# A change to a kernel

A Trainium2 kernel in raw Bass. Each change is traced through the code before it is run; then its result is given, and at the end why.

## The inputs

The reference program's inputs, by name, type and shape:

~~~text
x: float32 [128, 32, 512]
cond_512: float32 [128, 64]
L0_cond_weights: float32 [4, 32, 32, 3]
L0_cond_biases: float32 [4, 32]
L0_cond_mod_w: float32 [4, 32, 64]
L0_cond_mod_b: float32 [4, 32]
L0_ffn_W: float32 [512, 512]
L0_ffn_bias: float32 [512]
L0_ffn_A: float32 [16, 16, 512]
L0_ffn_Bf: float32 [16, 512, 16]
L0_ffn_coeffs: float32 [16]
L0_ffn_scales: float32 [16]
L1_cond_weights: float32 [4, 32, 32, 3]
L1_cond_biases: float32 [4, 32]
L1_cond_mod_w: float32 [4, 32, 64]
L1_cond_mod_b: float32 [4, 32]
L1_ffn_W_base: float32 [512, 512]
L1_ffn_b_base: float32 [512]
L1_ffn_W_router: float32 [8, 512]
L1_ffn_lora_A: float32 [8, 16, 512]
L1_ffn_lora_B: float32 [8, 512, 16]
L2_cond_weights: float32 [4, 32, 32, 3]
L2_cond_biases: float32 [4, 32]
L2_cond_mod_w: float32 [4, 32, 64]
L2_cond_mod_b: float32 [4, 32]
L2_ffn_gate: float32 [8, 16]
L2_ffn_kernel: float32 [512, 512]
L2_ffn_bias: float32 [512]
L2_ffn_lora_A: float32 [16, 32, 512]
L2_ffn_lora_B: float32 [16, 512, 32]
L2_ffn_lora_A_shared: float32 [32, 512]
L2_ffn_lora_B_shared: float32 [512, 32]
L3_cond_weights: float32 [4, 32, 32, 3]
L3_cond_biases: float32 [4, 32]
L3_cond_mod_w: float32 [4, 32, 64]
L3_cond_mod_b: float32 [4, 32]
L3_ffn_W_up: float32 [512, 512]
L3_ffn_gate_w: float32 [4, 512]
L3_ffn_expert_bias: float32 [4]
L3_ffn_lora_A: float32 [4, 8, 512]
L3_ffn_lora_B: float32 [4, 512, 8]
~~~

## The kernel

This version passes the check below. Parts that the changes do not touch are left out, as marked.

~~~python
from contextlib import ExitStack
import numpy as np
import concourse.bass as bass
from concourse import mybir
SAMPLES, CH, LEN = 128, 32, 512
LAYERS, CONVS, TAPS, STYLE = 4, 4, 3, 64
P = 128
ROWS = P // CH
GROUP = ROWS * ROWS
GROUPS = SAMPLES // GROUP
ITERS = GROUPS // 2
KB = LEN // P
HALO = LEN + 2
E1, R1 = 8, 16
R2 = 32
E3, R3 = 4, 8
SCALE = 1.0 / float(np.sqrt(CH * TAPS ** 2))
EPS = 1e-08
Z1 = E1 * R1 + 2 * E1
Z23 = 2 * R2
LORA1_SCALE = 2.0
LOWEST = -3.0e38
F32 = mybir.dt.float32
F32R = mybir.dt.float32r
PASSES = ((0, 0), (0, 1), (1, 0))
ALU = mybir.AluOpType
ACT = mybir.ActivationFunctionType
AX = mybir.AxisListType
T_A, T_A2, T_B, T_B2, T_S = 0, CONVS, CONVS + 1, CONVS + 2, CONVS + 4
T_E = T_S + 1
KINDS = T_E + 4
GF = 2 * ROWS
RAW, TAPS_V, GHOSTS = 2 * TAPS - 1, 2 * TAPS + 2, 2
PAIRS_V = ((3, 0), (1, 1), (5, -1))
PAD = 2
ON_ACT, ON_DVE = (0, 2), (1, 3)
DOWN = (
# ... lines 38 to 40 left out
DOWN_FACTORS = (0.125, 0.375)
def product_tiles(pe, banks, keep, l):
    for s, at, first, count in (*((t, CH * t, 0, TAPS) for t in range(TAPS)),
                                (TAPS, RAW * CH, TAPS - 1, 1), (TAPS + 1, (RAW + 1) * CH, 0, 1)):
        for d in range(ROWS):
            for r in range(ROWS):
                rows, c = slice(CH * r, CH * (r + 1)), (r + d) % ROWS
                last = pe.matmul(banks[r][CH * c:CH * (c + 1), at:at + count * CH], keep["up"][rows, l, s],
                                 keep["w2s"][rows, (r + c) % ROWS, first * CH:(first + count) * CH],
                                 start=(s == 0), stop=True, skip_group_check=True)
    return last
def conv0_tiles(pe, banks, keep, l):
    for t in range(TAPS):
        for d in range(ROWS):
            for r in range(ROWS):
                rows, c = slice(CH * r, CH * (r + 1)), (r + d) % ROWS
                last = pe.matmul(banks[r][CH * c:CH * (c + 1)], keep["cw"][rows, 0, l, t],
                                 keep["xs"][rows, (r + c) % ROWS, t:t + LEN],
                                 start=(t == 0), stop=(t == TAPS - 1), skip_group_check=True)
    return last
# ... lines 61 to 64 left out
    for i, (tap, count, parity, start, length, at) in enumerate(steps):
# ... lines 66 to 74 left out
def down_tiles(pe, banks, keep, l, u):
    for t in range(TAPS):
        for d in range(ROWS):
            for h in range(2):
                rows, c = slice(2 * CH * h, 2 * CH * (h + 1)), (2 * h + d) % ROWS
                a = (2 * u + h - c) % ROWS
                last = pe.matmul(banks[2 * u + h][CH * a:CH * (a + 1)], keep["down"][rows, l, t],
                                 keep["y2"][u][rows, c, t:t + LEN],
                                 start=(t == 0), stop=(t == TAPS - 1), skip_group_check=True)
    return last
def setup_program(nc, ctx, io, keep, scratch):
    def sb(name, shape, dt=F32):
        return ctx.enter_context(nc.sbuf_tensor(name, shape, dt))
    def sem(name):
        return ctx.enter_context(nc.semaphore(name))
    LK = LAYERS * CONVS
    GR = GROUPS * ROWS
# ... lines 92 to 99 left out
    SIDES = (0, 1, 3, 2, 2)
# ... lines 101 to 106 left out
    BIASES = LAYERS * 3 * 2 * GR
# ... lines 108 to 112 left out
    DN = LAYERS * TAPS * CH
# ... lines 114 to 125 left out
    a1, b1 = flat[:, 0:KB * P].rearrange("p (k n) -> p k n", k=KB), flat[:, KB * P:KB * P + LEN]
# ... lines 127 to 137 left out
    bank_a, bank_b = keep["bank_a"], keep["bank_b"]
# ... lines 139 to 148 left out
        sem(n) for n in ("mod_done", "mod_ready", "square_ready", "var_done", "var_ready",
                         "root_ready", "chain", "a_ready", "table_ready"))
    squares, sum_ready, blocks, pads_zero, up_ready, scale_ready, down_ready = (
        sem(n) for n in ("squares", "sum_ready", "blocks", "pads_zero", "up_ready", "scale_ready", "down_ready"))
    w2_out, w0_copied = sem("w2_out"), sem("w0_copied")
    bias_w_ready, bias_v_ready, bias_done, bias_copied = (
        sem(n) for n in ("bias_w_ready", "bias_v_ready", "bias_done", "bias_copied"))
    mix_done, b0_ready, w0_done, w0_ready, w2_done, w2_ready, gm_ready = (
        sem(n) for n in ("mix_done", "b0_ready", "w0_done", "w0_ready", "w2_done", "w2_ready", "gm_ready"))
    a2_done, b2_done, a2_hi, a2_lo, b2_hi, b2_lo = (
        sem(n) for n in ("a2_done", "b2_done", "a2_hi", "a2_lo", "b2_hi", "b2_lo"))
# ... lines 160 to 170 left out
    def column(kind, r):
        return table[:, 0, 0, kind, r:r + 1]
    with nc.Block() as block:
# ... lines 174 to 209 left out
        def _(act):
# ... lines 211 to 235 left out
            def products(n):
                act.wait_ge(keep["pr_done"], n + 1)
                if n:
                    act.wait_ge(keep["wv_ready"], n)
                for r in range(ROWS):
                    a.activation(raw_v[:, r, 1:RAW + 1].rearrange("p k o -> p (k o)"), bank_a[r][:, 0:RAW * CH],
                                 ACT.Copy).then_inc(keep["raw_ready"], 1)
                    a.activation(wv[:, r, TAPS_V:].rearrange("p k o -> p (k o)"),
                                 bank_a[r][:, RAW * CH:(RAW + GHOSTS) * CH], ACT.Copy).then_inc(keep["ghosts_ready"], 1)
            def evacuate_2(u):
                scale, bank = (T_A + 2, T_A2)[u], (bank_b, bank_a)[u]
                act.wait_ge(keep["c2_done"], u + 1)
                for r in ON_ACT:
                    a.activation(y2[u][:, r, 1:LEN + 1], bank[r][:], ACT.Identity, bias=column(T_B2 + u, r),
                                 scale=column(scale, r)).then_inc(keep["y2_act"], 1)
            products(0)
            for p in range(KB):
# ... lines 253 to 258 left out
                act.wait_ge(w0_done, p + 1)
                a.activation(w0_add[:, p], bank_a[p][:], ACT.Copy).then_inc(w0_copied, 1)
            act.wait_ge(bias_done, 1)
            for i in range(2):
                a.activation(bias_2[:, 2 * i:2 * i + 2].rearrange("p l k u f -> p (l k u f)"),
                             bank_a[i][:, 0:2 * 3 * 2 * GR], ACT.Copy).then_inc(bias_copied, 1)
            act.wait_ge(table_ready, 1)
            evacuate_2(0)
# ... lines 267 to 277 left out
            for name, raw, hi, *_ in small:
                act.wait_ge(loaded[name], 16 * (len(PASSES) if name == "b3" else 1))
                a.activation(hi, raw, ACT.Copy).then_inc(small_hi, 1)
            for h in range(2):
# ... lines 282 to 285 left out
        def _(pool):
            g = nc.gpsimd
            def scaled_weights(n):
                if n:
                    pool.wait_ge(keep["pr_done"], n)
                g.tensor_tensor(w2s[:], cw[:, 2, 0].rearrange("p t o -> p (t o)").unsqueeze(1)
                                .broadcast_to((P, ROWS, TAPS * CH)),
                                table[:, 0, 0, T_A + 1, ROWS * n:ROWS * (n + 1)].unsqueeze(2)
                                .broadcast_to((P, ROWS, TAPS * CH)), ALU.mult).then_inc(keep["w2s_ready"], 1)
            def scaled_input(n):
                for b in range(ROWS):
                    pool.wait_ge(keep["x_loaded"][b], 16 * (n + 1))
                    g.tensor_tensor(xs[:, b, 1:LEN + 1], keep["x_in"][:, b],
                                    column(T_S, ROWS * n + b).broadcast_to((P, LEN)),
                                    ALU.mult).then_inc(keep["xs_ready"], 1)
            def blurred(n):
                pool.wait_ge(keep["raw_ready"], ROWS * (n + 1))
                for i, (src, dst, at) in enumerate(((raw_v, sum_v[0], 1), (sum_v[0], sum_v[1], 1), (sum_v[1], wv, 0))):
                    if i:
                        pool.wait_ge(keep["v_sums"], 2 * n + i)
                    count = RAW + 1 + i
                    ins = g.tensor_tensor(dst[:, :, at:at + count].rearrange("p r k o -> p r (k o)"),
                                          src[:, :, 0:count].rearrange("p r k o -> p r (k o)"),
                                          src[:, :, 1:count + 1].rearrange("p r k o -> p r (k o)"), ALU.add)
                    ins.then_inc(keep["v_sums"] if i < 2 else keep["wv_ready"], 1)
            pool.wait_ge(loaded["cw"], 16)
            pool.wait_ge(scale_ready, 1)
# ... lines 313 to 341 left out
        def _(dve):
            v = nc.vector
            steps = 0
            def then(ins):
                nonlocal steps
                steps += 1
                ins.then_inc(chain, 1)
                dve.wait_ge(chain, steps)
            def wide(small_, n):
                return small_.unsqueeze(2).broadcast_to((P, small_.shape[1], n))
# ... lines 352 to 370 left out
            def m(k, side):
                return mod[:, :, k, side].rearrange("p l (i c) -> p i l c", i=ITERS)
            def m_v(k, u):
                return mod_v[:, :, k, u].rearrange("p l (i c) -> p i l c", i=ITERS)
            def d(side):
                return demod[:, :, side].rearrange("p l (i c) -> p i l c", i=ITERS)
            def bias(k):
                return conv_b[:, :, k].unsqueeze(1).unsqueeze(3).broadcast_to((P, ITERS, LAYERS, GF))
            S_SIDE = 0
# ... lines 380 to 432 left out
            def blocks_of(terms):
                out, (t0, f0), *rest = terms
                out = w_dn[:, :, out]
                if not rest:
                    v.tensor_copy(out, part_dn[:, :, t0, f0]).then_inc(blocks, 1)
                    return
                (t1, f1), *rest = rest
                ins = v.tensor_tensor(out, part_dn[:, :, t0, f0], part_dn[:, :, t1, f1], ALU.add)
                for t2, f2 in rest:
                    then(ins)
                    ins = v.tensor_tensor(out, out, part_dn[:, :, t2, f2], ALU.add)
                ins.then_inc(blocks, 1)
# ... lines 445 to 464 left out
            def evacuate_2(u):
                scale, bank = (T_A + 2, T_A2)[u], (bank_b, bank_a)[u]
                dve.wait_ge(keep["c2_done"], u + 1)
                for r in ON_DVE:
                    v.tensor_scalar(y2[u][:, r, 1:LEN + 1], bank[r][:], column(scale, r), column(T_B2 + u, r),
                                    ALU.mult, ALU.add).then_inc(keep["y2_dve"], 1)
                dve.wait_ge(keep["y2_dve"], 2 * u + 2)
                dve.wait_ge(keep["y2_act"], 2 * u + 2)
                ends = y2[u][:, :, 1:LEN + 1:LEN - 1]
                v.tensor_tensor(ends, ends, table[:, 0, 0, T_E + 2 * u:T_E + 2 * u + 2, 0:ROWS]
                                .rearrange("p e r -> p r e"), ALU.add).then_inc(keep["y2_ends"], 1)
# ... lines 476 to 495 left out
        def _(pe):
# ... lines 497 to 503 left out
            for l in range(LAYERS):
                for k in range(2):
                    for g in range(ROWS):
                        last = pe.matmul(mod_v_ps[CH * g:CH * (g + 1), l, k].rearrange("p u f -> p (u f)"),
                                         mod_w[:, CONVS * l + 2 + k], cond_v[:, g].rearrange("s u f -> s (u f)"),
                                         start=True, stop=True)
            last.then_inc(mod_done, 1)
            pe.wait_ge(sum_ready, 1)
            pe.wait_ge(square_ready, 1)
            for l in range(LAYERS):
                for i, k in enumerate(SIDES):
                    out = var_last_ps[:, l] if i == 4 else var_ps[:, l, i]
                    for r in range(ROWS):
                        rows = slice(CH * r, CH * (r + 1))
                        last = pe.matmul(out[rows], sq[rows, l, k, 0], mod_sq[rows, l, i], start=True, stop=True)
            last.then_inc(var_done, 1)
            pe.wait_ge(up_ready, 1)
            pe.wait_ge(keep["w2s_ready"], 1)
            pe.wait_ge(mod_ready, 3)
            product_tiles(pe, bank_a, keep, 0).then_inc(keep["pr_done"], 1)
            pe.wait_ge(keep["xs_ready"], ROWS)
            pe.wait_ge(pads_zero, 1)
# ... lines 526 to 528 left out
            pe.wait_ge(loaded["a0"], 16)
            pe.wait_ge(keep["raw_ready"], ROWS)
            pe.wait_ge(keep["ghosts_ready"], ROWS)
            for p in range(KB):
                for kk in range(2):
                    last = pe.matmul(bank_a[p][:], a0[:, kk, p * P:(p + 1) * P], b0[:, kk], start=(kk == 0), stop=(kk == 1))
                last.then_inc(w0_done, 1)
            pe.wait_ge(bias_w_ready, 1)
            pe.wait_ge(bias_v_ready, 1)
            pe.wait_ge(w0_copied, 2)
            for l in range(LAYERS):
                for kind in range(3):
                    at = (l % 2 * 3 + kind) * 2 * GR
                    for r in range(ROWS):
                        rows = slice(CH * r, CH * (r + 1))
                        last = pe.matmul(bank_a[l // 2][rows, at:at + 2 * GR], bias_w[rows, l, r % 2, kind],
                                         bias_v[rows, l].rearrange("p u f -> p (u f)"), start=True, stop=True)
            last.then_inc(bias_done, 1)
            pe.wait_ge(keep["y0_act"], 2)
            pe.wait_ge(keep["y0_dve"], 2)
# ... lines 549 to 551 left out
            pe.wait_ge(bias_copied, 2)
            conv2_tiles(pe, bank_a, keep, 1).then_inc(keep["c2_done"], 1)
            pe.wait_ge(loaded["as2"], 16)
            pe.wait_ge(loaded["bs2"], 16)
            pe.wait_ge(keep["y2_ends"], 1)
            for p in range(KB):
                pe.matmul(w2_ps[p][:], as2[:, p * P:(p + 1) * P], bs2[:], start=True, stop=True).then_inc(w2_done, 1)
            pe.wait_ge(keep["w2s_ready"], 2)
            pe.wait_ge(keep["y2_ends"], 2)
            product_tiles(pe, bank_a, keep, 0).then_inc(keep["pr_done"], 1)
            pe.wait_ge(gm_ready, 4)
            pe.wait_ge(loaded["a2"], 16)
            pe.wait_ge(loaded["b2"], 16)
            g2 = gmat[:].rearrange("p k b r -> p k (b r)")
            for banks, raw, done, added in ((b2_ps, b2, b2_done, 2), (a2_ps, a2, a2_done, KB)):
                pe.wait_ge(w2_ready, added)
                for h in range(2):
                    for kk in range(4):
                        last = pe.matmul(banks[h][:], g2[:, kk, h * P:(h + 1) * P], raw[:, kk],
                                         start=(kk == 0), stop=(kk == 3))
                    last.then_inc(done, 1)
            pe.wait_ge(down_ready, 1)
            pe.wait_ge(keep["raw_ready"], 2 * ROWS)
            pe.wait_ge(keep["ghosts_ready"], 2 * ROWS)
            for u in range(2):
                down_tiles(pe, bank_a, keep, 0, u).then_inc(keep["dn_done"], 1)
def main_program(nc, ctx, io, keep, scratch):
    def sb(name, shape, dt=F32):
        return ctx.enter_context(nc.sbuf_tensor(name, shape, dt))
    def sem(name):
        return ctx.enter_context(nc.semaphore(name))
    x_in = keep["x_in"]
    x = [keep["x0"], sb("x1", [P, ROWS, LEN])]
    xs, y0, w2s, raw_v, sum_v, wv = (keep[n] for n in ("xs", "y0", "w2s", "raw_v", "sum_v", "wv"))
    y2, y3 = keep["y2"], keep["y3"]
    y3t = [sb(f"y3t_{part}", [P, KB, GROUP * CH], F32R) for part in ("hi", "lo")]
    z_raw = sb("z_raw", [P, GROUP * CH])
    logits = sb("logits", [P, GROUP * CH])
    z_sum = sb("z_sum", [P, ROWS, Z23])
    z = sb("z", [P, ROWS, P])
    zt = [sb(f"zt_{part}", [P, GROUP * CH], F32R) for part in ("hi", "lo")]
    lg, r_a, r_b, oh, oh2, ex = (sb(n, [P, ROWS, E1]) for n in ("lg", "r_a", "r_b", "oh", "oh2", "ex"))
    m1, m2, ix, den = (sb(n, [P, ROWS]) for n in ("m1", "m2", "ix", "den"))
    w_raw, w_sum = keep["w_raw"], keep["w_sum"]
    w = [[sb(f"w{u}_{part}", [P, KB, LEN], F32R) for part in ("hi", "lo")] for u in range(2)]
    out_tiles = [sb(f"out_tile{u}", [P, LEN]) for u in range(2)]
    ident = keep["ident"]
    bank_a, bank_b = keep["bank_a"], keep["bank_b"]
    z_ps, logit_ps = bank_b[0], bank_b[1]
    zt_ps = logit_ps
    lin_ps = [bank_b[2], bank_b[3], bank_b[0], bank_b[1]]
    x_loaded = keep["x_loaded"]
    adapters_loaded = sem("adapters_loaded")
    w_raw_loaded, w_hi, w_lo, w_kept = (sem(n) for n in ("w_raw_loaded", "w_hi", "w_lo", "w_kept"))
    eff_done, w_sum_ready = sem("eff_done"), sem("w_sum_ready")
    w_loaded = [sem(f"w_loaded{u}") for u in range(2)]
    stored = [sem(f"stored{u}") for u in range(2)]
    xs_ready, xb_ready, c2_done, dn_done = (keep[n] for n in ("xs_ready", "xb_ready", "c2_done", "dn_done"))
    tr_done = sem("tr_done")
    c0_done, pr_done, w2s_ready, v_sums, wv_ready, raw_ready, ghosts_ready, y0_act, y0_dve = (
        keep[n] for n in ("c0_done", "pr_done", "w2s_ready", "v_sums", "wv_ready", "raw_ready", "ghosts_ready",
                          "y0_act", "y0_dve"))
    y2_act, y2_dve, y2_ends = (keep[n] for n in ("y2_act", "y2_dve", "y2_ends"))
    y3_act, y3_dve = sem("y3_act"), sem("y3_dve")
    y3t_hi, y3t_ready = sem("y3t_hi"), sem("y3t_ready")
    lin_done, x_ready = sem("lin_done"), sem("x_ready")
    z_done, z_raw_ready, z_turned, exp_in, exp_done, z_ready, zt_done, zt_hi, zt_ready, rchain = (
        sem(n) for n in ("z_done", "z_raw_ready", "z_turned", "exp_in", "exp_done", "z_ready", "zt_done", "zt_hi",
                         "zt_ready", "rchain"))
    STEP = 2 * LAYERS
    PHASES = ITERS * STEP
    EFF = (1, 4)
    def layer(n):
        return n % STEP // 2
    def group(n):
        return 2 * (n // STEP) + n % 2
    def tiles(n, t):
        return ROWS * n + t
    def evacuated(n, t=2):
        return 2 * n + t
    USES = 5
    def use(n):
        return USES * (n // STEP) + (0, 1, 2 + n % 2, 4)[layer(n)]
    MADE = [u for u in range(USES * ITERS) if u < USES or u % USES in (2, 3)]
    MADE_IN = {(0, 1, STEP - 5, STEP - 3, STEP - 2)[u % USES] + STEP * (u // USES): u for u in MADE}
    def made(u, t):
        return KB * MADE.index(u) + t
    def loads(u):
        return sum(1 for v in range(USES, u + 1) if v % 2 == u % 2 and v not in MADE)
    def before(n, layers):
        return sum(1 for i in range(n) if layer(i) in layers)
    def biased(n, t):
        return ROWS * before(n, (0, 1, 2)) + t
    def column(n, kind, r):
        at = ROWS * (n % 2) + r
        return keep["tab"][:, n // STEP, layer(n), kind, at:at + 1]
    def columns(n, kind):
        at = ROWS * (n % 2)
        return keep["tab"][:, n // STEP, layer(n), kind, at:at + ROWS]
    with nc.Block() as block:
        @block.sync
        def _(sp):
            def load_x(G):
                for b in range(ROWS):
                    sp.dma_start(x_in[:, b], io["x"][G][:, b]).then_inc(x_loaded[b], 16)
            def load_adapters(it):
                for g in range(2):
                    for j, (i_a, i_b) in enumerate(PASSES):
                        rows = slice(R2 * j, R2 * (j + 1))
                        sp.dma_start(keep["a2s"][rows, g].bitcast(F32),
                                     scratch["a2"][i_a][2 * it + g]).then_inc(adapters_loaded, 16)
                        sp.dma_start(keep["b2s"][rows, g].bitcast(F32),
                                     scratch["b2"][i_b][2 * it + g]).then_inc(adapters_loaded, 16)
            def load_raw(l):
                src = scratch["w2"] if l == 2 else io["w"][:, l]
                sp.dma_start(w_raw[:], src).then_inc(w_raw_loaded, 16)
            def keep_weights(u, l):
                sp.wait_ge(w_lo, made(u, KB))
                for i in range(2):
                    sp.dma_start(scratch["w"][i, l], w[u % 2][i][:].bitcast(F32)).then_inc(w_kept, 16)
            def load_weights(u, l):
                for i in range(2):
                    sp.dma_start(w[u % 2][i][:].bitcast(F32), scratch["w"][i, l]).then_inc(w_loaded[u % 2], 16)
# ... lines 675 to 678 left out
            load_raw(1)
            for n in range(1, PHASES + 1):
                l, it = layer(n), n // STEP
                if n % STEP < 2 and n + 1 < PHASES:
                    if n % 2 == 0:
                        sp.wait_ge(xb_ready, biased(n, ROWS))
                        load_x(group(n) + 1)
                    elif group(n) + 1 < GROUPS:
                        sp.wait_ge(xb_ready, biased(n, ROWS))
                        load_x(group(n) + 1)
                if n < 2:
                    keep_weights(1, 1)
                    load_raw(2)
                if n == STEP - 3:
                    sp.wait_ge(w_sum_ready, 2 * KB)
                    load_raw(3)
# ... lines 695 to 700 left out
                if n % STEP == STEP - 1 and it + 1 < ITERS:
                    sp.wait_ge(lin_done, tiles(n - 1, 0))
                    sp.wait_ge(w_kept, 32 * 3)
                    load_weights(USES * (it + 1), 0)
                if n % STEP == 1 and 0 < it < ITERS:
                    sp.wait_ge(lin_done, tiles(n - 1, 0))
                    load_weights(USES * it + 1, 1)
                if n % STEP == STEP - 2 and 0 < it:
                    sp.wait_ge(lin_done, tiles(n - 1, 0))
                    load_weights(USES * it + 4, 3)
                m = n - 1
                if m >= 0 and layer(m) == LAYERS - 1:
                    for b in range(ROWS):
                        sp.wait_ge(x_ready, tiles(m, b + 1))
                        sp.dma_start(io["out"][group(m)][:, b], out_tiles[b % 2][:]).then_inc(stored[b % 2], 16)
            for u in range(2):
                sp.wait_ge(stored[u], 16 * GROUPS * 2)
        @block.gpsimd
        def _(pool):
            g_ = nc.gpsimd
            def scaled_weights(n):
                pool.wait_ge(pr_done, n)
                g_.tensor_tensor(w2s[:], keep["cw"][:, 2, layer(n)].rearrange("p t o -> p (t o)").unsqueeze(1)
                                 .broadcast_to((P, ROWS, TAPS * CH)),
                                 columns(n, T_A + 1).unsqueeze(2).broadcast_to((P, ROWS, TAPS * CH)),
                                 ALU.mult).then_inc(w2s_ready, 1)
            def blurred(n):
                pool.wait_ge(raw_ready, tiles(n, ROWS))
                chain_ = ((raw_v, sum_v[0], 1), (sum_v[0], sum_v[1], 1), (sum_v[1], wv, 0))
                for i, (src, dst, at) in enumerate(chain_):
                    if i:
                        pool.wait_ge(v_sums, 2 * n + i)
                    count = RAW + 1 + i
                    ins = g_.tensor_tensor(dst[:, :, at:at + count].rearrange("p r k o -> p r (k o)"),
                                           src[:, :, 0:count].rearrange("p r k o -> p r (k o)"),
                                           src[:, :, 1:count + 1].rearrange("p r k o -> p r (k o)"), ALU.add)
                    ins.then_inc(v_sums if i < 2 else wv_ready, 1)
            for n in range(1, PHASES):
                l, g = layer(n), n % 2
                src = x[g] if l else x_in
                for b in range(ROWS if n > 1 else 0):
                    if l:
                        pool.wait_ge(x_ready, tiles(n - 2, b + 1))
                    else:
                        pool.wait_ge(x_loaded[b], 16 * (group(n) + 1))
# ... lines 746 to 755 left out
                if l < LAYERS - 1:
                    for b in range(ROWS):
                        if l == 0 and n >= 2:
                            pool.wait_ge(x_ready, tiles(n - 2, b + 1))
                        nc.gpsimd.tensor_tensor(x[g][:, b], src[:, b], keep["ob"][:, l], ALU.add).then_inc(xb_ready, 1)
                if n + 1 < PHASES:
# ... lines 762 to 764 left out
        def _(act):
            a = nc.scalar
            def evacuate_0(n):
                act.wait_ge(c0_done, n + 1)
                for r in ON_ACT:
                    a.activation(y0[:, r, PAD:PAD + LEN], bank_b[r][:], ACT.Identity, bias=column(n, T_B, r), scale=column(n, T_A, r)).then_inc(y0_act, 1)
            def evacuate_2(n, u):
                scale, bank = (T_A + 2, T_A2)[u], (bank_b, bank_a)[u]
                act.wait_ge(c2_done, 2 * n + u + 1)
                for r in ON_ACT:
                    a.activation(y2[u][:, r, 1:LEN + 1], bank[r][:], ACT.Identity, bias=column(n, T_B2 + u, r), scale=column(n, scale, r)).then_inc(y2_act, 1)
            def evacuate_3(n):
                for u in range(2):
                    act.wait_ge(dn_done, 2 * n + u + 1)
                    r = ON_ACT[u]
                    a.activation(y3[:, r], bank_a[r][:], ACT.Identity, bias=keep["cb3"][:, layer(n):layer(n) + 1], scale=column(n, T_A + 3, r)).then_inc(y3_act, 1)
            def products(n):
                act.wait_ge(pr_done, n + 1)
                act.wait_ge(wv_ready, n)
                for r in range(ROWS):
                    a.activation(raw_v[:, r, 1:RAW + 1].rearrange("p k o -> p (k o)"), bank_a[r][:, 0:RAW * CH],
                                 ACT.Copy).then_inc(raw_ready, 1)
                    a.activation(wv[:, r, TAPS_V:].rearrange("p k o -> p (k o)"),
                                 bank_a[r][:, RAW * CH:(RAW + GHOSTS) * CH], ACT.Copy).then_inc(ghosts_ready, 1)
            def turned(m):
                for k in range(KB):
                    act.wait_ge(tr_done, tiles(m, k + 1))
                    a.activation(y3t[0][:, k], bank_a[k][:], ACT.Copy).then_inc(y3t_hi, 1)
            def adapter(m):
                l = layer(m)
                if l in (1, 3):
                    act.wait_ge(z_done, before(m, (1, 3)) + 1)
                if l == 1:
                    a.activation(z_raw[:], z_ps[:], ACT.Copy)
                    a.activation(logits[0:2 * E1], logit_ps[0:2 * E1], ACT.Copy).then_inc(z_raw_ready, 1)
                elif l == 3:
                    a.activation(z_raw[:], z_ps[:], ACT.Copy).then_inc(z_raw_ready, 1)
            def exponentials(m):
                if layer(m) == 1:
                    act.wait_ge(exp_in, before(m, (1,)) + 1)
                    a.activation(ex[:], r_a[:], ACT.Exp).then_inc(exp_done, 1)
            def adapter_turned(m):
                if layer(m) in (1, 3):
                    rows = E1 * R1 if layer(m) == 1 else len(PASSES) * E3 * R3
                    act.wait_ge(zt_done, before(m, (1, 3)) + 1)
                    a.activation(zt[0][0:rows], zt_ps[0:rows], ACT.Copy).then_inc(zt_hi, 1)
            def weights_hi(u):
                raw = w_raw
                if u % USES in (2, 3):
                    raw = w_sum
                    act.wait_ge(w_sum_ready, KB * (2 * (u // USES) + u % USES - 1))
                    act.wait_ge(lin_done, tiles(STEP * (u // USES) + 2 * (u % USES - 1), 0))
                    if u < USES:
                        act.wait_ge(w_kept, 32 * (u - 1))
                else:
                    if u:
                        act.wait_ge(w_raw_loaded, 16 * (u - (u == 4)))
                    if u == 4:
                        act.wait_ge(lin_done, tiles(STEP - 3, 0))
                for k in range(KB):
                    a.activation(w[u % 2][0][:, k], raw[:, k], ACT.Copy).then_inc(w_hi, 1)
            evacuate_3(0)
            weights_hi(0)
            for n in range(1, PHASES + 1):
                m, convolve = n - 1, n < PHASES
                if convolve:
                    evacuate_0(n)
# ... lines 832 to 836 left out
                exponentials(m)
                if n + 1 < PHASES:
                    products(n + 1)
                adapter_turned(m)
# ... lines 841 to 844 left out
        @block.vector
        def _(dve):
            v = nc.vector
            steps = 0
            def then(ins):
                nonlocal steps
                steps += 1
                ins.then_inc(rchain, 1)
                dve.wait_ge(rchain, steps)
            def evacuate_0(n):
                dve.wait_ge(c0_done, n + 1)
                for r in ON_DVE:
                    v.tensor_scalar(y0[:, r, PAD:PAD + LEN], bank_b[r][:], column(n, T_A, r), column(n, T_B, r),
                                    ALU.mult, ALU.add).then_inc(y0_dve, 1)
            def evacuate_2(n, u):
                scale, bank = (T_A + 2, T_A2)[u], (bank_b, bank_a)[u]
                dve.wait_ge(c2_done, 2 * n + u + 1)
                for r in ON_DVE:
                    v.tensor_scalar(y2[u][:, r, 1:LEN + 1], bank[r][:], column(n, scale, r), column(n, T_B2 + u, r),
                                    ALU.mult, ALU.add).then_inc(y2_dve, 1)
                dve.wait_ge(y2_dve, tiles(n, 2 * u + 2))
                dve.wait_ge(y2_act, tiles(n, 2 * u + 2))
                ends = y2[u][:, :, 1:LEN + 1:LEN - 1]
                at = ROWS * (n % 2)
                v.tensor_tensor(ends, ends, keep["tab"][:, n // STEP, layer(n), T_E + 2 * u:T_E + 2 * u + 2, at:at + ROWS]
                                .rearrange("p e r -> p r e"), ALU.add).then_inc(y2_ends, 1)
            def evacuate_3(n):
                for u in range(2):
                    dve.wait_ge(dn_done, 2 * n + u + 1)
                    r = ON_DVE[u]
                    v.tensor_scalar(y3[:, r], bank_a[r][:], column(n, T_A + 3, r), keep["cb3"][:, layer(n):layer(n) + 1],
                                    ALU.mult, ALU.add).then_inc(y3_dve, 1)
            def turned(m):
                for k in range(KB):
                    dve.wait_ge(y3t_hi, tiles(m, k + 1))
                    v.tensor_tensor(y3t[1][:, k], bank_a[k][:], y3t[0][:, k].bitcast(F32),
                                    ALU.subtract).then_inc(y3t_ready, 1)
            def residual(m, b):
                l, g = layer(m), m % 2
                dve.wait_ge(lin_done, tiles(m, b + 1))
                if l < LAYERS - 1:
                    dve.wait_ge(xb_ready, biased(m, b + 1))
                    result = x[g][:, b]
                else:
                    result = out_tiles[b % 2][:]
                    if group(m) or b >= 2:
                        dve.wait_ge(stored[b % 2], 16 * (2 * group(m) + b // 2))
                v.tensor_tensor(result, lin_ps[b][:], x[g][:, b], ALU.add).then_inc(x_ready, 1)
            def wide(small, e):
                return small[:].unsqueeze(2).broadcast_to((P, ROWS, e))
            def best(scores, e, mask, top):
                iota = keep["iota"][:, 0:e].unsqueeze(1).broadcast_to((P, ROWS, e))
                then(v.tensor_reduce(top[:], scores, AX.X, ALU.max))
                then(v.tensor_tensor(r_b[:, :, 0:e], scores, wide(top, e), ALU.is_equal))
                then(v.tensor_tensor(r_b[:, :, 0:e], r_b[:, :, 0:e], iota, ALU.mult))
                then(v.tensor_reduce(ix[:], r_b[:, :, 0:e], AX.X, ALU.min))
                then(v.tensor_tensor(mask[:, :, 0:e], wide(ix, e), iota, ALU.is_equal))
            def gated(m):
                l = layer(m)
                if l not in (1, 3):
                    return
                e, r = (E1, R1) if l == 1 else (E3, R3)
                dve.wait_ge(z_turned, before(m, (1, 3)) + 1)
                if l == 1:
                    parts = logit_ps[:].rearrange("p (t c) -> p t c", c=P)
                    then(v.tensor_copy(lg[:], parts[:, :, 0:e]))
                    then(v.tensor_tensor(lg[:], lg[:], parts[:, :, e:2 * e], ALU.add))
                else:
                    parts = z_ps[:].rearrange("p (t c) -> p t c", c=P)
                    then(v.tensor_copy(z_sum[:], parts[:, :, 0:Z23]))
                    then(v.tensor_tensor(z_sum[:], z_sum[:], parts[:, :, Z23:2 * Z23], ALU.add))
                    then(v.tensor_tensor(lg[:, :, 0:e], z_sum[:, :, e * r:e * r + e],
                                         keep["eb3"][:].unsqueeze(1).broadcast_to((P, ROWS, e)), ALU.add))
                best(lg[:, :, 0:e], e, oh, m1)
                if l == 1:
                    v.tensor_tensor(r_a[:], lg[:], wide(m1, e), ALU.subtract).then_inc(exp_in, 1)
                    then(v.scalar_tensor_tensor(out=lg[:], in0=oh[:], scalar=LOWEST, in1=lg[:],
                                                op0=ALU.mult, op1=ALU.add))
                    best(lg[:], e, oh2, m2)
# ... lines 924 to 928 left out
                    then(v.scalar_tensor_tensor(out=oh[:], in0=oh[:], scalar=LORA1_SCALE, in1=wide(den, e),
                                                op0=ALU.mult, op1=ALU.mult))
                copies = 1 if l == 1 else len(PASSES)
                for t in range(ROWS):
                    low = z_ps[:, P * t:P * t + e * r] if l == 1 else z_sum[:, t, 0:e * r]
                    ins = v.tensor_tensor(
                        z[:, t, 0:copies * e * r].rearrange("p (c e r) -> p c e r", c=copies, r=r),
# ... lines 936 to 938 left out
                ins.then_inc(z_ready, 1)
            def effective(m, half):
                if m % STEP not in EFF:
                    return
                e = 2 * (m // STEP) + EFF.index(m % STEP)
                dve.wait_ge(w_raw_loaded, 16 * (2 if m < STEP else 4))
                if e:
                    u = USES * ((e - 1) // 2) + 2 + (e - 1) % 2
                    dve.wait_ge(w_lo, made(u, KB))
                for k in (2 * half, 2 * half + 1):
                    dve.wait_ge(eff_done, KB * e + k + 1)
                    v.tensor_tensor(w_sum[:, k], bank_b[k][:], w_raw[:, k], ALU.add).then_inc(w_sum_ready, 1)
            def adapter_turned(m):
                l = layer(m)
                if l in (1, 3):
                    rows = slice(0, E1 * R1) if l == 1 else slice(2 * E3 * R3, 3 * E3 * R3)
                    dve.wait_ge(zt_hi, before(m, (1, 3)) + 1)
                    v.tensor_tensor(zt[1 if l == 1 else 0][rows], zt_ps[rows], zt[0][rows].bitcast(F32),
                                    ALU.subtract).then_inc(zt_ready, 1)
            evacuate_3(0)
            v.memset(logits[:], 0.0)
            for n in range(1, PHASES + 1):
                m, convolve = n - 1, n < PHASES
                if convolve:
                    evacuate_0(n)
                turned(m)
                plain = layer(m) in (0, 2)
                if convolve:
                    evacuate_2(n, 0)
# ... lines 968 to 983 left out
        def _(pe):
            def conv0(n):
                if n >= 2:
                    pe.wait_ge(x_ready, tiles(n - 2, ROWS))
                    if (n - 2) % STEP in EFF:
                        pe.wait_ge(w_sum_ready, summed(n - 2) + KB)
                pe.wait_ge(xs_ready, tiles(n, ROWS))
                conv0_tiles(pe, bank_b, keep, layer(n)).then_inc(c0_done, 1)
            def products(n):
                pe.wait_ge(w2s_ready, n + 1)
                pe.wait_ge(y2_ends, 2 * n)
                product_tiles(pe, bank_a, keep, layer(n)).then_inc(pr_done, 1)
            def conv2(n, u):
                if u == 0:
                    pe.wait_ge(y0_act, evacuated(n))
                    pe.wait_ge(y0_dve, evacuated(n))
                    pe.wait_ge(wv_ready, n + 1)
                    pe.wait_ge(ghosts_ready, tiles(n, ROWS))
                elif n:
                    pe.wait_ge(y3t_ready, tiles(n - 1, KB))
                conv2_tiles(pe, (bank_b, bank_a)[u], keep, u).then_inc(c2_done, 1)
            def down(n, u):
                pe.wait_ge(y2_ends, 2 * n + 2)
                if n + 1 < PHASES:
                    pe.wait_ge(raw_ready, tiles(n + 1, ROWS))
                    pe.wait_ge(ghosts_ready, tiles(n + 1, ROWS))
                down_tiles(pe, bank_a, keep, layer(n), u).then_inc(dn_done, 1)
            def turn(m):
                pe.wait_ge(y3_act, evacuated(m))
                pe.wait_ge(y3_dve, evacuated(m))
                for k in range(KB):
                    for b in range(ROWS):
                        ins = pe.transpose(bank_a[k][:, P * b:P * (b + 1)], y3[:, b, P * k:P * (k + 1)], ident[:])
                    ins.then_inc(tr_done, 1)
            def adapter(m, convolve):
                l = layer(m)
                if l not in (1, 3):
                    return
                pe.wait_ge(y3t_ready, tiles(m, KB))
                if convolve:
                    pe.wait_ge(y2_ends, 2 * (m + 1) + 1)
                else:
                    pe.wait_ge(x_ready, tiles(m - 1, ROWS))
                if l == 1:
                    for k in range(KB):
                        for i, (ai, yi) in enumerate(PASSES):
                            pe.matmul(z_ps[:], keep["a1"][ai][:, k], y3t[yi][:, k],
                                      start=(k == 0 and i == 0), stop=(k == KB - 1 and i == 2))
                ps, columns, weights_ = (logit_ps, 2 * E1, keep["r1"]) if l == 1 else (z_ps, 2 * Z23, keep["a3"])
                for k in range(KB):
                    for yi in range(2):
                        ins = pe.matmul(ps[0:columns], weights_[:, k], y3t[yi][:, k],
                                        start=(k == 0 and yi == 0), stop=(k == KB - 1 and yi == 1))
                ins.then_inc(z_done, 1)
            def effective(m, half):
                if m % STEP not in EFF:
                    return
                g = EFF.index(m % STEP)
                pe.wait_ge(adapters_loaded, 192 * (m // STEP + 1))
                if half:
                    pe.wait_ge(x_ready, tiles(m, 2))
                for k in (2 * half, 2 * half + 1):
                    pe.matmul(bank_b[k][:], keep["a2s"][:, g, P * k:P * (k + 1)], keep["b2s"][:, g],
                              start=True, stop=True).then_inc(eff_done, 1)
            def to_tokens(m):
                l = layer(m)
                if l not in (1, 3):
                    return
                pe.wait_ge(z_raw_ready, before(m, (1, 3)) + 1)
                for t in range(ROWS):
                    tokens = slice(P * t, P * (t + 1))
                    ins = pe.transpose(z_ps[:, tokens], z_raw[:, tokens], ident[:])
                    if l == 1:
                        ins = pe.transpose(logit_ps[:, tokens], logits[:, tokens], ident[:])
                ins.then_inc(z_turned, 1)
            def adapter_turn(m):
                l = layer(m)
                if l not in (1, 3):
                    return
                rows = E1 * R1 if l == 1 else len(PASSES) * E3 * R3
                pe.wait_ge(z_ready, before(m, (1, 3)) + 1)
                for t in range(ROWS):
                    ins = pe.transpose(zt_ps[0:rows, P * t:P * (t + 1)], z[:, t, 0:rows], ident[:])
                ins.then_inc(zt_done, 1)
            def base(m, b):
                l = layer(m)
                for k in range(KB):
                    for i, (yi, wi) in enumerate(PASSES):
                        ins = pe.matmul(lin_ps[b][:], y3t[yi][:, k, P * b:P * (b + 1)], w[use(m) % 2][wi][:, k],
                                        start=(k == 0 and i == 0), stop=(k == KB - 1 and i == 2 and l in (0, 2)))
                if l in (0, 2):
                    ins.then_inc(lin_done, 1)
            def adapted(m, b):
                l = layer(m)
                if l not in (1, 3):
                    return
                tokens = slice(P * b, P * (b + 1))
                if l == 1:
                    for i, (zi, bi) in enumerate(PASSES):
                        ins = pe.matmul(lin_ps[b][:], zt[zi][:, tokens], keep["b1"][bi][:], start=False, stop=(i == 2))
                else:
                    ins = pe.matmul(lin_ps[b][:], zt[0][0:len(PASSES) * E3 * R3, tokens], keep["b3s"][:],
                                    start=False, stop=True)
                ins.then_inc(lin_done, 1)
            def weights(m, convolve):
                if convolve:
                    pe.wait_ge(y2_ends, 2 * (m + 1) + 1)
                u = use(m)
                if u in MADE:
                    pe.wait_ge(w_lo, made(u, KB))
                else:
                    pe.wait_ge(w_loaded[u % 2], 32 * loads(u))
            def linear_back(m):
                adapter_turn(m)
                base(m, 2)
                pe.wait_ge(zt_ready, before(m, (1, 3)) + 1)
                for b in range(3):
                    adapted(m, b)
                base(m, 3)
                adapted(m, 3)
            def summed(m):
                return KB * (2 * (m // STEP) + EFF.index(m % STEP))
            for n in range(1, PHASES + 1):
                m, convolve = n - 1, n < PHASES
                adapts = layer(m) in (1, 3)
                if convolve:
                    conv0(n)
                turn(m)
                if convolve:
                    conv2(n, 0)
                    conv2(n, 1)
                if adapts:
                    adapter(m, convolve)
                pe.wait_ge(y3t_ready, tiles(m, KB))
                weights(m, convolve)
                base(m, 0)
                effective(m, 0)
                if adapts:
                    to_tokens(m)
                    base(m, 1)
                if n + 1 < PHASES:
                    products(n + 1)
                if adapts:
                    linear_back(m)
                else:
                    base(m, 1)
                    if m % STEP in EFF:
                        pe.wait_ge(w_sum_ready, summed(m) + 2)
                    base(m, 2)
                    base(m, 3)
                    effective(m, 1)
                if convolve:
                    down(n, 0)
                    down(n, 1)
def build(nc, io):
    with ExitStack() as ctx:
        def sb(name, shape, dt=F32):
            return ctx.enter_context(nc.sbuf_tensor(name, shape, dt))
        def pair(name, shape):
            return [sb(f"{name}_{part}", shape, F32R) for part in ("hi", "lo")]
        def ksem(name):
            return ctx.enter_context(nc.semaphore(name))
        keep = {
            **{n: ksem(n) for n in ("xs_ready", "c0_done", "pr_done", "w2s_ready", "v_sums", "wv_ready", "raw_ready",
                                    "ghosts_ready", "y0_act", "y0_dve", "c2_done", "dn_done", "xb_ready",
                                    "y2_act", "y2_dve", "y2_ends")},
            "a2_out": [ksem(f"a2_out{i}") for i in range(4)],
            "bank_a": [ctx.enter_context(nc.psum_tensor(f"bank_a{r}", [P, LEN], F32)) for r in range(ROWS)],
            "bank_b": [ctx.enter_context(nc.psum_tensor(f"bank_b{r}", [P, LEN], F32)) for r in range(ROWS)],
            "y2": [sb(f"y2_{u}", [P, ROWS, HALO]) for u in range(2)],
            "y3": sb("y3", [P, ROWS, LEN]),
            "x0": sb("x0", [P, ROWS, LEN]),
            "w_raw": sb("w_raw", [P, KB, LEN]),
            "w_sum": sb("w_sum", [P, KB, LEN]),
            "xs": sb("xs", [P, ROWS, HALO]),
            "y0": sb("y0", [P, ROWS, LEN + 2 * PAD]),
            "w2s": sb("w2s", [P, ROWS, TAPS * CH]),
            "raw_v": sb("raw_v", [P, ROWS, RAW + 2, CH]),
            "sum_v": [sb(f"sum{i}_v", [P, ROWS, RAW + 2 + i, CH]) for i in (1, 2)],
            "wv": sb("wv", [P, ROWS, TAPS_V + GHOSTS, CH]),
            "x_in": sb("x_in", [P, ROWS, LEN]),
            "x_loaded": [ctx.enter_context(nc.semaphore(f"x_loaded{b}")) for b in range(ROWS)],
            "cw": sb("cw", [P, CONVS, LAYERS, TAPS, CH]),
            "tab": sb("tab", [P, ITERS, LAYERS, KINDS, GF]),
            "up": sb("w_up", [P, LAYERS, TAPS + GHOSTS, CH]),
            "down": sb("w_down", [P, LAYERS, TAPS, CH]),
            "ob": sb("ob", [P, 3, LEN]),
            "ident": sb("ident", [P, P]),
            "iota": sb("iota", [P, 8]),
            "a1": pair("a1", [P, KB, P]),
            "r1": sb("r1", [P, KB, 2 * E1], F32R),
            "b1": pair("b1", [P, LEN]),
            "a2s": sb("a2s", [len(PASSES) * R2, 2, LEN], F32R),
            "b2s": sb("b2s", [len(PASSES) * R2, 2, LEN], F32R),
# ... lines 1178 to 1182 left out
        scratch = {
            "w": nc.dram_tensor("w_scratch", [2, LAYERS, P, KB, LEN], F32).ap(),
            "w2": nc.dram_tensor("w2_scratch", [P, KB, LEN], F32).ap(),
            "a2": nc.dram_tensor("a2_scratch", [2, 8, R2, LEN], F32).ap(),
            "b2": nc.dram_tensor("b2_scratch", [2, 8, R2, LEN], F32).ap(),
# ... lines 1188 to 1192 left out
def host_layout(i):
    c = np.ascontiguousarray
    def rows(a):
        return c(a.reshape((KB, P) + a.shape[1:]).swapaxes(0, 1))
    def rep(a):
        return c(np.tile(a, (ROWS,) + (1,) * (a.ndim - 1)))
    def every(a):
        return c(np.tile(a[None], (P,) + (1,) * a.ndim))
# ... lines 1201 to 1207 left out
    at = np.arange(ROWS)
# ... lines 1209 to 1220 left out
    return {k: c(a) for k, a in {
# ... lines 1222 to 1234 left out
        "iota": np.tile(np.arange(8, dtype=np.float32) - 8.0, (P, 1)),
# ... lines 1236 to 1240 left out
        "delta": np.tile(np.eye(R2, dtype=np.float32), (ROWS, 1)),
# ... lines 1242 to 1248 left out
def kernel(**inputs):
    import concourse.bacc as bacc
    from concourse.bass_utils import run_bass_kernel_spmd
    arrays = host_layout({k: np.asarray(v) for k, v in inputs.items()})
    nc = bacc.Bacc("TRN2", target_bir_lowering=False, num_devices=1)
    io = {k: nc.dram_tensor(f"in_{k}", a.shape, mybir.dt.from_np(a.dtype), kind="ExternalInput").ap()
          for k, a in arrays.items()}
    io["out"] = nc.dram_tensor("out_x", arrays["x"].shape, F32, kind="ExternalOutput").ap()
    build(nc, io)
    r = run_bass_kernel_spmd(nc, [{f"in_{k}": a for k, a in arrays.items()}], core_ids=[0])
    y = r.results[0]["out_x"].reshape(GROUPS, ROWS, CH, ROWS, LEN)
    return np.ascontiguousarray(y.transpose(0, 1, 3, 2, 4)).reshape(SAMPLES, CH, LEN)
~~~

## The check

Each version is built for the chip and then run in the instruction-level simulator with its race detector on. The run must end, and the outputs must be finite and agree with the reference within bounds. A version can fail by a data race, a semaphore race, a deadlock, NaN or inf, wrong values, a read of memory that it has not written, or a refusal by the build. The simulator fills memory that was never written with NaN and refuses most reads of bytes that still belong to an earlier tile.

## Change 1, to the kernel above

~~~diff
--- before.py
+++ after.py
@@ -598,7 +598,7 @@
     ident = keep["ident"]
     bank_a, bank_b = keep["bank_a"], keep["bank_b"]
     z_ps, logit_ps = bank_b[0], bank_b[1]
-    zt_ps = logit_ps
+    zt_ps = bank_a[3]
     lin_ps = [bank_b[2], bank_b[3], bank_b[0], bank_b[1]]
     x_loaded = keep["x_loaded"]
     adapters_loaded = sem("adapters_loaded")
@@ -1062,17 +1062,24 @@
                     return
                 rows = E1 * R1 if l == 1 else len(PASSES) * E3 * R3
                 pe.wait_ge(z_ready, before(m, (1, 3)) + 1)
+                if m + 2 < PHASES:
+                    pe.wait_ge(raw_ready, tiles(m + 2, ROWS))
+                    pe.wait_ge(ghosts_ready, tiles(m + 2, ROWS))
                 for t in range(ROWS):
                     ins = pe.transpose(zt_ps[0:rows, P * t:P * (t + 1)], z[:, t, 0:rows], ident[:])
                 ins.then_inc(zt_done, 1)
-            def base(m, b):
-                l = layer(m)
+            def base(m, pair, swap):
+                HALF = P // 2
+                last = swap == 1 and layer(m) in (0, 2)
                 for k in range(KB):
                     for i, (yi, wi) in enumerate(PASSES):
-                        ins = pe.matmul(lin_ps[b][:], y3t[yi][:, k, P * b:P * (b + 1)], w[use(m) % 2][wi][:, k],
-                                        start=(k == 0 and i == 0), stop=(k == KB - 1 and i == 2 and l in (0, 2)))
-                if l in (0, 2):
-                    ins.then_inc(lin_done, 1)
+                        for h in range(2):
+                            b, rows = 2 * pair + (h + swap) % 2, slice(HALF * h, HALF * (h + 1))
+                            ins = pe.matmul(lin_ps[b][:], y3t[yi][rows, k, P * b:P * (b + 1)],
+                                            w[use(m) % 2][wi][rows, k], start=(swap == 0 and k == 0 and i == 0),
+                                            stop=(last and k == KB - 1 and i == 2), skip_group_check=True)
+                if last:
+                    ins.then_inc(lin_done, 2)
             def adapted(m, b):
                 l = layer(m)
                 if l not in (1, 3):
@@ -1094,13 +1101,13 @@
                 else:
                     pe.wait_ge(w_loaded[u % 2], 32 * loads(u))
             def linear_back(m):
+                base(m, 0, 1)
                 adapter_turn(m)
-                base(m, 2)
+                base(m, 1, 0)
+                base(m, 1, 1)
                 pe.wait_ge(zt_ready, before(m, (1, 3)) + 1)
-                for b in range(3):
+                for b in range(ROWS):
                     adapted(m, b)
-                base(m, 3)
-                adapted(m, 3)
             def summed(m):
                 return KB * (2 * (m // STEP) + EFF.index(m % STEP))
             for n in range(1, PHASES + 1):
@@ -1116,21 +1123,21 @@
                     adapter(m, convolve)
                 pe.wait_ge(y3t_ready, tiles(m, KB))
                 weights(m, convolve)
-                base(m, 0)
-                effective(m, 0)
+                base(m, 0, 0)
                 if adapts:
                     to_tokens(m)
-                    base(m, 1)
+                else:
+                    base(m, 0, 1)
+                    effective(m, 0)
                 if n + 1 < PHASES:
                     products(n + 1)
                 if adapts:
                     linear_back(m)
                 else:
-                    base(m, 1)
                     if m % STEP in EFF:
                         pe.wait_ge(w_sum_ready, summed(m) + 2)
-                    base(m, 2)
-                    base(m, 3)
+                    base(m, 1, 0)
+                    base(m, 1, 1)
                     effective(m, 1)
                 if convolve:
                     down(n, 0)
~~~

### Trace

1. The hunks, in order.
   - `zt_ps` moves from `logit_ps` (`bank_b[1]`) to `bank_a[3]`.
   - `adapter_turn` gains waits on `raw_ready` and `ghosts_ready`, skipped when `m + 2 >= PHASES`.
   - `base(m, b)` becomes `base(m, pair, swap)`: 64-row matmuls into two `lin_ps` banks, and `lin_done` rises by 2 at once.
   - `linear_back` is reordered, and `adapted` runs for all four banks together.
   - The main PE loop calls the new `base`, and `effective(m, 0)` follows pair 0.

2. Constants: GROUPS = 128 / 16 = 8, ITERS = 4, STEP = 8, PHASES = 32. `lin_ps` 0 to 3 are `bank_b[2]`, `bank_b[3]`, `bank_b[0]`, `bank_b[1]`.

3. Is `bank_a[3]` free when `adapter_turn` writes it? Take m = 2, n = 3. `turn(2)` filled it, and `y3t_ready` at `tiles(2, 4)` = 12 closes the ACT and DVE reads. `conv2(3, 1)` may then fill it; `products(4)` waits `y2_ends` at 8. The products are read by ACT, and the new waits ask `tiles(4, 4)` = 20, the full count through product 4. Each bank has its own increments, so that read is finished. The line `pe.wait_ge(ghosts_ready, tiles(m + 2, ROWS))` closes it for m up to 29.

4. Can that wait deadlock? ACT's `products(n + 1)` comes before `adapter_turned(m)`. It needs `pr_done` from PE's `products(n + 1)`, issued before `linear_back`, and `wv_ready` at n + 1, which PE had already awaited in `conv2(n, 0)`. `exponentials(m)` stands earlier on ACT; its input follows `to_tokens`, also earlier on PE. No cycle appears.

5. The skipped cases are m = 30 and m = 31.
   - For m = 31, `convolve` is false; the last use of `bank_a[3]` is `turn(31)`, closed by `y3t_ready`.
   - For m = 30, `conv2(31, 1)` fills `bank_a[3]`, and no `products(32)` brings the wait for `y2_ends` at 64. `weights` waits only for 63, the first half. Order could still come through `z_ready`, if DVE runs `evacuate_2(31, 1)` before `gated(30)`: that function waits both engines' y2 counts. The DVE order is partly left out, so this stays open and is not counted as a fault.

6. Who overwrites `zt_ps` later? ACT reads it before `zt_hi`; DVE reads it after that and raises `zt_ready`. PE awaits `zt_ready` in `linear_back` before `down(n, 1)` writes `bank_a[3]`. Closed.

7. Are pair 1's banks free in an adapting phase? `base(m, 1, 0)` writes `z_ps` and `logit_ps`. It follows `adapter_turn`'s wait on `z_ready`, raised by DVE at the end of `gated`; for l = 1 the printed z multiply reads `z_ps`, and the logits were copied to `lg` earlier. The zt data is no longer in `logit_ps`, so the old wait before bank 3 is not needed. Pair 0 needs `bank_b[2]` and `bank_b[3]` evacuated: `weights` waits `y2_ends` at 2n + 1. At m = 31, `adapter` waits for the previous residuals. Closed.

8. Effective weights: m = 1 and m = 4 modulo 8 are plain phases. `effective(m, 0)` writes `bank_b[0]` and `bank_b[1]`; pair 1 follows `w_sum_ready` at `summed(m) + 2`. Half 1 writes `bank_b[2]` and `bank_b[3]` after `x_ready` at `tiles(m, 2)`. Both orders stand.

9. Is the sum complete? With swap 0, rows 0:64 feed b = 2·pair and rows 64:128 feed 2·pair + 1. Swap 1 exchanges them. Each bank receives 12 + 12 matmuls, and only its first has `start`. Each full K product is formed. `adapted` adds with `start=False`; no other start clears these banks in between.

10. `ins.then_inc(lin_done, 2)` sits on the h = 1 matmul, whose bank is 2·pair; the other bank's final matmul precedes it. The Trainium skill's TensorE page says MATMULs start and finish in program order, so one increment covers both. Values go 4m + 2, 4m + 4; the residual waits 4m + 1 to 4m + 4 are met. The overview lists compute increments as 1, so a 2 could displease a builder check; nothing printed decides that.

11. Operand legality: both operands start at partition 0 or 64 and have 64 rows, like the row halves of `down_tiles`. Output is 128 partitions by 512 fp32, one bank. Start partitions agree for `y3t` and `w`.

12. Which banks do the two row tiles hold together? Within swap 0 of pair 0, h = 0 writes `bank_b[2]` and h = 1 writes `bank_b[3]`; they differ. Now the boundary in a plain phase, where `base(m, 0, 1)` directly follows `base(m, 0, 0)`:
   - matmul 23 (k = 3, i = 1's successor i = 2, h = 0): rows 0:64, `bank_b[2]`
   - matmul 24 (h = 1): rows 64:128, `bank_b[3]`
   - next matmul (swap 1, h = 0): rows 0:64, `bank_b[3]`
   - next (h = 1): rows 64:128, `bank_b[2]`.

13. Does anything keep the third from overlapping the second? They use different row groups, and the Trainium skill's TensorE page has such matmuls run concurrently, starting about 4 ns apart while each streams 512 columns. Program order of starts and ends does not separate them. Both write all four quadrants of `bank_b[3]`. The PSUM page says different row tiles must not access one bank at the same time, that software must order them, and that same bank × quadrant raises a collision. No semaphore lies between the two `base` calls.

14. Does the older code have the same contact? `conv0_tiles` and `product_tiles` bind row tile r to `banks[r]`; `down_tiles` binds half h to `banks[2 * u + h]`. The variance and bias loops keep each row tile in its own quadrant. So none of these loops has it within itself, and the swap is the first place where two row tiles of one mode meet in a bank × quadrant with no wait between. `conv2_tiles` is partly left out.

15. The other boundaries: `base(m, 1, 0)` to `base(m, 1, 1)` is adjacent in both plain and adapting phases, on `bank_b[1]`. Pair 0 in adapting phases is separated by `to_tokens`, `products` or their waits. The contact therefore recurs in every phase, first at m = 0.

16. Weighing: the dataflow, counts and moved banks hold, apart from the open m = 30 order and the increment of 2. The fault met first is the unordered pair of row tiles on one bank at the swap, from the first phase onward. It depends on the checker treating PE row tiles as concurrent. The forecast is a data race in the form of a PSUM bank conflict, with a pass possible if PE queue order is taken as enough.

Verdict before the run: it fails with a data race (chance of passing: 42 in 100).

### Result

The version failed with a data race.

~~~text
PsumBankConflict: PSUM bank conflict (core 0): PE WRITE(bank_b3) and the earlier PE WRITE(bank_b3) both use PSUM bank 7, partitions 0-31, and nothing orders them: the earlier instruction is PE instruction #820 and engine PE is only synchronized with PE instructions through #740. PSUM collision: two Tensor Engine matmuls from different row tiles (stationary operands at SBUF partitions 64 and 0, tiling mode 64x128) write the same PSUM bank quadrant (partitions 0-127 and 0-127) without ordering. The PE array runs different row tiles of one tiling mode concurrently; on trn2 this is NRT error 1004 (PSUM_COLLISION) at 4 or more fp32 columns per matmul and silently wrong sums at 1-2 columns.
Prior Instruction I-5274 :  PE Matmult out=[dt.float32@bank_b3_set:[[512, 128], [1, 512]]] in=[dt.float32r@w0_hi_set+132608:[[2048, 64], [1, 512]], dt.float32r@y3t_lo_set+132736:[[2048, 64], [1, 128]]] start_tensor_calc=False stop_tensor_calc=False tile_size=(64, 128) tile_position=(64, 0) 
Current Instruction I-5275 :  PE Matmult out=[dt.float32@bank_b3_set:[[512, 128], [1, 512]]] in=[dt.float32r@w0_hi_set:[[2048, 64], [1, 512]], dt.float32r@y3t_hi_set+128:[[2048, 64], [1, 128]]] start_tensor_calc=False stop_tensor_calc=False tile_size=(64, 128) tile_position=(0, 0) 
~~~

## Trying a fix

Steps 12 to 15 found this. PE #820, I-5274, is the last `swap == 0` matmul, stationary partition 64, writing `bank_b3`; I-5275 opens `swap == 1` from partition 0 on that bank. PE is synchronized only through #740. Each exchange needs a completion wait; step 5's open m = 30 order gets one too.

~~~diff
--- before.py
+++ after.py
@@ -616,4 +616,5 @@
     y3t_hi, y3t_ready = sem("y3t_hi"), sem("y3t_ready")
     lin_done, x_ready = sem("lin_done"), sem("x_ready")
+    half_done = sem("half_done")
     z_done, z_raw_ready, z_turned, exp_in, exp_done, z_ready, zt_done, zt_hi, zt_ready, rchain = (
         sem(n) for n in ("z_done", "z_raw_ready", "z_turned", "exp_in", "exp_done", "z_ready", "zt_done", "zt_hi",
@@ -1066,4 +1067,6 @@
                     pe.wait_ge(raw_ready, tiles(m + 2, ROWS))
                     pe.wait_ge(ghosts_ready, tiles(m + 2, ROWS))
+                elif m + 1 < PHASES:
+                    pe.wait_ge(y2_ends, 2 * (m + 2))
                 for t in range(ROWS):
                     ins = pe.transpose(zt_ps[0:rows, P * t:P * (t + 1)], z[:, t, 0:rows], ident[:])
@@ -1072,4 +1075,6 @@
                 HALF = P // 2
                 last = swap == 1 and layer(m) in (0, 2)
+                if swap:
+                    pe.wait_ge(half_done, 2 * m + pair + 1)
                 for k in range(KB):
                     for i, (yi, wi) in enumerate(PASSES):
@@ -1079,4 +1084,6 @@
                                             w[use(m) % 2][wi][rows, k], start=(swap == 0 and k == 0 and i == 0),
                                             stop=(last and k == KB - 1 and i == 2), skip_group_check=True)
+                if swap == 0:
+                    ins.then_inc(half_done, 1)
                 if last:
                     ins.then_inc(lin_done, 2)
~~~

Each phase raises `half_done` once per pair, so `2 * m + pair + 1` names exactly the matching first half, and in-order completion covers both of its banks. The m = 30 wait asks `y2_ends` for 64; DVE likely reaches it as in earlier phases. Remaining risks are one more semaphore, a group check on `adapted` after `skip_group_check` matmuls, and the `lin_done` increment of 2. None appears decisive, so a pass is more likely. Chance of passing: 80 in 100.

The patched version stopped with an error in the simulator.

~~~text
RuntimeError: I-6323: start=False matmul into bank_b2 outside an open accumulation group in that PSUM bank (none started, already stopped, or the data belongs to another group): missing start=True?
~~~

### A second try, on top of the first

The bank conflict is gone, so its wait held; a second fault that it hid now shows, the one the first forecast named as a group check on `adapted`. I-6323 is a `start=False` matmul into `bank_b2`, which is `lin_ps[0]`. Phases 0 and 1 are plain and finish inside `base`; the first adapting phase is m = 2, where `adapted(2, 0)` adds to `bank_b2` under the ordinary group check. Its sum was started in `base(2, 0, 0)`, whose matmuls change 1 gave `skip_group_check=True`, so likely no open group was recorded. The older `base` had no such argument. Each bank has one start at swap 0 and one stop, in `base` or `adapted`, so the argument is unneeded. Removing it restores the check for all four banks; spreading it to `adapted` would only silence it.

~~~diff
--- before.py
+++ after.py
@@ -1083,5 +1083,5 @@
                             ins = pe.matmul(lin_ps[b][:], y3t[yi][rows, k, P * b:P * (b + 1)],
                                             w[use(m) % 2][wi][rows, k], start=(swap == 0 and k == 0 and i == 0),
-                                            stop=(last and k == KB - 1 and i == 2), skip_group_check=True)
+                                            stop=(last and k == KB - 1 and i == 2))
                 if swap == 0:
                     ins.then_inc(half_done, 1)
~~~

The start in `base` should now open a group in each `lin_ps` bank, which stays open through `swap == 1` until `base` or `adapted` stops it. The older code likewise held several banks open at once. The new risk is that the check treats the two 64-row tiles as different groups although their output is the same whole bank. Later phases, including m = 30, have not been reached, so some doubt stays; a pass is still likelier. Chance of passing: 82 in 100.

The patched version passed the check.

The runs confirm that `half_done` orders each pair's two halves and that dropping `skip_group_check` lets `adapted` continue the sum under the ordinary check; the patched version was not run on a chip. The wait cures the bank conflict. The second try leaves every `start` and `stop` value as it was: it changes only which matmuls the group check counts. The `y2_ends` wait at m = 30 rests on DVE lines left out and was never tested alone, so it may be extra order.

## Why change 1 failed

The rule is in the message and on the Trainium skill's PSUM page: different row tiles of one tiling mode run concurrently, may not write one bank and quadrant together, and software must order them. Before the change each `base` matmul contracted all 128 rows, so one bank's sum never passed between row tiles.

The second fault has its own rule: the simulator accepts a checked `start=False` matmul only inside an open accumulation group in that bank. As long as `adapted` is itself checked, the sum that it continues therefore has to be started by a matmul that the check counts.

The chip would report the first fault too: the PSUM page measured error 1004 for such pairs at 4 or more fp32 columns, and these write 512.

The trace in hindsight. The forecast was right. Steps 12 and 13 decided it: they name the very pair, rows 64:128 then rows 0:64 on `bank_b[3]` with no semaphore between. Step 14's contrast with `conv0_tiles` and `down_tiles` holds.

Step 15 claims more than the printed lines show at "separated by `to_tokens`, `products` or their waits": `z_raw_ready`, `w2s_ready` and `y2_ends` are, by their printed waits, fed by work issued before `base(m, 0, 0)`, so none of them is seen to show it finished (part of the Pool and DVE order is left out); at m = 30 and m = 31 `products` is skipped and `z_raw_ready` is the only wait there. The 128-row transposes of `to_tokens` do stand between the halves; no run tells whether they suffice, since the patch adds `half_done` there too. Pair 1 still recurs in every phase.

Step 9 followed the sum but not the check: it did not ask how `start=False` in `adapted`, without `skip_group_check`, fits a sum whose start carried it. The first try's run stopped there.

The increment of 2 in step 10 is settled: the build accepted it and the patched version passed with it. The m = 30 order of step 5 stays open for the failing version, since the patched version adds a wait there. Step 16's doubt about PE queue order is settled against that order.

To carry over. When different row tiles of one tiling mode write the same PSUM bank and quadrant, as at a swap between two halves of a contraction, the completion of the earlier matmul must be ordered before the later one; PE program order between them does not suffice. Check also that every checked matmul continuing a sum meets a group whose start the check counted.
